# Layer 1 attention: a different PSUM bank and a later issue point for the previous pair's softmax sums, across the tensor and scalar engine programs

A Trainium2 kernel in raw Bass, reviewed for correctness before it was run.

## The reference

~~~python
import numpy as np
import jax
import jax.numpy as jnp
def _softmax(x, axis=-1):
    return jax.nn.softmax(x, axis=axis)
def _gelu(x):
    return jax.nn.gelu(x, approximate=True)
def _silu(x):
    return jax.nn.silu(x)
def _sigmoid(x):
    return jax.nn.sigmoid(x)
def _layernorm(x, axis=-1, eps=1e-5):
    m = jnp.mean(x, axis=axis, keepdims=True)
    v = jnp.var(x, axis=axis, keepdims=True)
    return (x - m) / jnp.sqrt(v + eps)
def _scatter_add(tgt, idx, src, axis=0):
    return tgt.at[idx].add(src)
def _segment_sum(src, seg, n):
    return jax.ops.segment_sum(src, seg, n)
kernel_name = 'mk_conv_seq_d2_conv_nchw512_80eca2'
def setup_inputs(seed: int = 0):
    np.random.seed(seed)
    _w = jnp.asarray
    def _rec_inputs():
        import jax
        import jax.numpy as jnp
        _gk = jax.random.key(seed)
        x = -0.0002928 + 1 * jax.random.normal(jax.random.fold_in(_gk, 1), (8, 512, 32, 32), jnp.float32)
        return x
    x = _rec_inputs()
    def _L0_conv_setup():
        import jax, jax.numpy as jnp
        import numpy as np
        B, C, H, W = (8, 512, 32, 32)
        HEADS = 8
        EPS = 1e-05
        def conv1x1(X, Wt, b):
            return jnp.einsum('co,bohw->bchw', Wt, X) + b[None, :, None, None]
        key = jax.random.key(seed)
        ks = jax.random.split(key, 9)
        s = 0.02
        f32 = jnp.float32
        return {'X': jax.random.normal(ks[0], (B, C, H, W), f32), 'Wq': jax.random.normal(ks[1], (C, C), f32) * s, 'bq': jnp.zeros((C,), f32), 'Wk': jax.random.normal(ks[2], (C, C), f32) * s, 'bk': jnp.zeros((C,), f32), 'Wv': jax.random.normal(ks[3], (C, C), f32) * s, 'bv': jnp.zeros((C,), f32), 'Wo': jax.random.normal(ks[4], (C, C), f32) * s, 'bo': jnp.zeros((C,), f32), 'gamma': jnp.ones((C,), f32), 'beta': jnp.zeros((C,), f32)}
    _L0_conv_all = _L0_conv_setup()
    _L0_conv_in = {k: v for k, v in _L0_conv_all.items() if k in ('Wq', 'bq', 'Wk', 'bk', 'Wv', 'bv', 'Wo', 'bo', 'gamma', 'beta', )}
    del _L0_conv_all
    def _L1_conv_setup():
        import jax, jax.numpy as jnp
        import numpy as np
        B, C, H, W = (8, 512, 32, 32)
        NUM_HEADS = 8
        NUM_GROUPS = 32
        EPS = 1e-05
        def _group_norm(x, gamma, beta):
            b, c, l = x.shape
            xg = x.reshape(b, NUM_GROUPS, c // NUM_GROUPS * l)
            mean = jnp.mean(xg, axis=-1, keepdims=True)
            var = jnp.var(xg, axis=-1, keepdims=True)
            xn = ((xg - mean) * jax.lax.rsqrt(var + EPS)).reshape(b, c, l)
            return xn * gamma[None, :, None] + beta[None, :, None]
        key = jax.random.key(seed)
        ks = jax.random.split(key, 7)
        x = jax.random.normal(ks[0], (B, C, H, W), dtype=jnp.float32)
        gamma = jnp.ones((C,), dtype=jnp.float32)
        beta = jnp.zeros((C,), dtype=jnp.float32)
        w_qkv = jax.random.normal(ks[1], (3 * C, C), dtype=jnp.float32) * (1.0 / np.sqrt(C))
        b_qkv = jax.random.normal(ks[2], (3 * C,), dtype=jnp.float32) * 0.01
        w_proj = jax.random.normal(ks[3], (C, C), dtype=jnp.float32) * (1.0 / np.sqrt(C))
        b_proj = jax.random.normal(ks[4], (C,), dtype=jnp.float32) * 0.01
        return {'x': x, 'gamma': gamma, 'beta': beta, 'w_qkv': w_qkv, 'b_qkv': b_qkv, 'w_proj': w_proj, 'b_proj': b_proj}
    _L1_conv_all = _L1_conv_setup()
    _L1_conv_in = {k: v for k, v in _L1_conv_all.items() if k in ('gamma', 'beta', 'w_qkv', 'b_qkv', 'w_proj', 'b_proj', )}
    del _L1_conv_all
    return {
        "x": x,
        "L0_conv_Wq": _L0_conv_in["Wq"],
        "L0_conv_bq": _L0_conv_in["bq"],
        "L0_conv_Wk": _L0_conv_in["Wk"],
        "L0_conv_bk": _L0_conv_in["bk"],
        "L0_conv_Wv": _L0_conv_in["Wv"],
        "L0_conv_bv": _L0_conv_in["bv"],
        "L0_conv_Wo": _L0_conv_in["Wo"],
        "L0_conv_bo": _L0_conv_in["bo"],
        "L0_conv_gamma": _L0_conv_in["gamma"],
        "L0_conv_beta": _L0_conv_in["beta"],
        "L1_conv_gamma": _L1_conv_in["gamma"],
        "L1_conv_beta": _L1_conv_in["beta"],
        "L1_conv_w_qkv": _L1_conv_in["w_qkv"],
        "L1_conv_b_qkv": _L1_conv_in["b_qkv"],
        "L1_conv_w_proj": _L1_conv_in["w_proj"],
        "L1_conv_b_proj": _L1_conv_in["b_proj"],
    }
def reference(x, L0_conv_Wq, L0_conv_bq, L0_conv_Wk, L0_conv_bk, L0_conv_Wv, L0_conv_bv, L0_conv_Wo, L0_conv_bo, L0_conv_gamma, L0_conv_beta, L1_conv_gamma, L1_conv_beta, L1_conv_w_qkv, L1_conv_b_qkv, L1_conv_w_proj, L1_conv_b_proj):
    import jax
    import jax.numpy as jnp
    def _L0_conv_ref(X, Wq, bq, Wk, bk, Wv, bv, Wo, bo, gamma, beta):
        import jax, jax.numpy as jnp
        import numpy as np
        B, C, H, W = (8, 512, 32, 32)
        HEADS = 8
        EPS = 1e-05
        def conv1x1(X, Wt, b):
            return jnp.einsum('co,bohw->bchw', Wt, X) + b[None, :, None, None]
        b, c, h, w = X.shape
        d = c // HEADS
        n = h * w
        K = conv1x1(X, Wq, bq).reshape(b, HEADS, d, n)
        Q = conv1x1(X, Wk, bk).reshape(b, HEADS, d, n)
        V = conv1x1(X, Wv, bv).reshape(b, HEADS, d, n)
        M = jnp.einsum('bhmn,bhen->bhme', K, V)
        Out = jnp.einsum('bhme,bhmn->bhen', M, Q)
        Out = Out.reshape(b, c, h, w)
        Out = conv1x1(Out, Wo, bo) + X
        mean = Out.mean(axis=(0, 2, 3), keepdims=True)
        var = Out.var(axis=(0, 2, 3), keepdims=True)
        Out = (Out - mean) * jax.lax.rsqrt(var + EPS)
        return Out * gamma[None, :, None, None] + beta[None, :, None, None]
    def _L1_conv_ref(x, gamma, beta, w_qkv, b_qkv, w_proj, b_proj):
        import jax, jax.numpy as jnp
        import numpy as np
        B, C, H, W = (8, 512, 32, 32)
        NUM_HEADS = 8
        NUM_GROUPS = 32
        EPS = 1e-05
        def _group_norm(x, gamma, beta):
            b, c, l = x.shape
            xg = x.reshape(b, NUM_GROUPS, c // NUM_GROUPS * l)
            mean = jnp.mean(xg, axis=-1, keepdims=True)
            var = jnp.var(xg, axis=-1, keepdims=True)
            xn = ((xg - mean) * jax.lax.rsqrt(var + EPS)).reshape(b, c, l)
            return xn * gamma[None, :, None] + beta[None, :, None]
        b, c, h, w = x.shape
        L = h * w
        xf = x.reshape(b, c, L)
        xn = _group_norm(xf, gamma, beta)
        qkv = jnp.einsum('oc,bcl->bol', w_qkv, xn) + b_qkv[None, :, None]
        ch = c // NUM_HEADS
        q, k, v = jnp.split(qkv, 3, axis=1)
        bh = b * NUM_HEADS
        q = q.reshape(bh, ch, L)
        k = k.reshape(bh, ch, L)
        v = v.reshape(bh, ch, L)
        scale = 1.0 / np.sqrt(np.sqrt(ch))
        weight = jnp.einsum('bct,bcs->bts', q * scale, k * scale)
        weight = jax.nn.softmax(weight.astype(jnp.float32), axis=-1).astype(q.dtype)
        a = jnp.einsum('bts,bcs->bct', weight, v)
        hid = a.reshape(b, c, L)
        hid = jnp.einsum('oc,bcl->bol', w_proj, hid) + b_proj[None, :, None]
        return (xf + hid).reshape(b, c, h, w)
    def _gn(v, G=32, eps=1e-5):
        B_, C_, H_, W_ = v.shape
        g = v.reshape(B_, G, C_ // G, H_, W_)
        m = jnp.mean(g, axis=(2, 3, 4), keepdims=True)
        s = jnp.var(g, axis=(2, 3, 4), keepdims=True)
        return ((g - m) / jnp.sqrt(s + eps)).reshape(v.shape)
    def _ln_c(v, eps=1e-6):
        m = jnp.mean(v, axis=1, keepdims=True)
        s = jnp.var(v, axis=1, keepdims=True)
        return (v - m) / jnp.sqrt(s + eps)
    def _ln_t(v, eps=1e-5):
        m = jnp.mean(v, axis=-1, keepdims=True)
        s = jnp.var(v, axis=-1, keepdims=True)
        return (v - m) / jnp.sqrt(s + eps)
    def _to_tokens(v):
        B_, C_, H_, W_ = v.shape
        return v.reshape(B_, C_, H_ * W_).transpose(0, 2, 1)
    def _from_tokens(t, like):
        B_, C_, H_, W_ = like.shape
        return t.transpose(0, 2, 1).reshape(B_, C_, H_, W_)
    x = _L0_conv_ref(x, L0_conv_Wq, L0_conv_bq, L0_conv_Wk, L0_conv_bk, L0_conv_Wv, L0_conv_bv, L0_conv_Wo, L0_conv_bo, L0_conv_gamma, L0_conv_beta)
    x = _L1_conv_ref(x, L1_conv_gamma, L1_conv_beta, L1_conv_w_qkv, L1_conv_b_qkv, L1_conv_w_proj, L1_conv_b_proj)
    return x
_drawn_inputs = setup_inputs
def setup_inputs(seed=0):
    import zlib
    import numpy as np
    out = dict(_drawn_inputs(seed))
    spreads = {'L0_conv_bq': (0.0, 0.1),
     'L0_conv_bk': (0.0, 0.1),
     'L0_conv_bv': (0.0, 0.1),
     'L0_conv_bo': (0.0, 0.8),
     'L0_conv_gamma': (1.0, 0.2),
     'L0_conv_beta': (0.0, 0.1),
     'L1_conv_gamma': (1.0, 0.2),
     'L1_conv_beta': (0.0, 0.1)}
    factors = {'L1_conv_b_qkv': 6.138, 'L1_conv_b_proj': 6.26}
    for name, (base, spread) in spreads.items():
        noise = np.random.default_rng([zlib.crc32(name.encode()), seed]).standard_normal(out[name].shape)
        drawn = base * np.exp(spread * noise) if base else spread * noise
        out[name] = jnp.asarray(drawn.astype(out[name].dtype))
    for name, factor in factors.items():
        out[name] = (out[name] * factor).astype(out[name].dtype)
    return out
~~~

## The kernel before

This version passed the check below.

Parts that the change does not touch are left out, as marked.

~~~python
from contextlib import ExitStack
import numpy as np
import concourse.bass as bass
from concourse import mybir
F32 = mybir.dt.float32
F32R = mybir.dt.float32r
ALU = mybir.AluOpType
ACT = mybir.ActivationFunctionType
AX_X = mybir.AxisListType.X
B, C, N = 8, 512, 1024
P = 128
HEADS = 8
D = C // HEADS
CT = C // P
NT = N // P
HALF = 512
NH = N // HALF
GROUPS = 32
GC = C // GROUPS
EPS = 1e-5
XT_SLOTS = 4
SLOTS = 3
GRAN = 16
HI, LO = 0, 1
THREE = ((HI, HI), (HI, LO), (LO, HI))
# ... lines 26 to 40 left out
def build(nc, x, wq_t, wv_t, wk, wo_t, bq0, bv0, bk0, bo0, gamma0, beta0, gamma1, beta1, w1, bqkv1, bproj1, out):
    y_dram = nc.dram_tensor("y_dram", [B, C, N], F32).ap()
    xn_dram = nc.dram_tensor("xn_dram", [B, P, 2, CT, N], F32R).ap()
    w1_dram = nc.dram_tensor("w1_dram", [GRAN, P, 2, CT, P], F32R).ap()
# ... lines 45 to 51 left out
    with ExitStack() as ctx:
        def sb(name, shape, dt):
            return ctx.enter_context(nc.sbuf_tensor(name, shape, dt))
        def sem(name):
            return ctx.enter_context(nc.semaphore(name))
        R_SIZE, A_SIZE = 265 * 128, 64 * 256
# ... lines 58 to 96 left out
        SMALL = 676
# ... lines 98 to 120 left out
        mask = sb("mask", [P, NT], F32)
        sums4 = sb("sums4", [P, HALF], F32)[:, :]
        k_raw = sb("k_raw", [P, P + HALF], F32)[:, :]
        k_hi = (u3, bq3)
        psum = [ctx.enter_context(nc.psum_tensor(f"psum{i}", [P, 2, HALF], F32)) for i in range(4)]
        def bank(i):
            return psum[i // 2][:, i % 2, :]
        w_loaded = [sem("w_loaded0"), sem("w_loaded1")]
        consts_loaded = sem("consts_loaded")
# ... lines 130 to 170 left out
        k_full = [sem("k_full0"), sem("k_full1")]
        k_free = [sem("k_free0"), sem("k_free1")]
        q_full = [sem("q_full0"), sem("q_full1")]
        q_free = [sem("q_free0"), sem("q_free1")]
        k_copied = sem("k_copied")
        k_step = sem("k_step")
        v_first_full, v_first_done = sem("v_first_full"), sem("v_first_done")
        sums_full, sums_copied = sem("sums_full"), sem("sums_copied")
        sums_inverted = sem("sums_inverted")
        quarters_inverted = sem("quarters_inverted")
# ... lines 181 to 209 left out
        G_S, T_S, U_S, A_S, SPLITS = NT, NT + CT, NT + 2 * CT, NT + 3 * CT, NT + 4 * CT
        G0 = [min(g, CT - 2) * P for g in range(CT)]
        AHEAD = 3
        U_STEPS = 5
        def ring_bank(t):
            return bank(4 + t % 4)
        def k_bank(half):
            return psum[2 * half][:, 1 - half]
        def max_copy(k):
            return mx[:, k % NH * HALF:(k % NH + 1) * HALF]
        def q_bank(half):
            return psum[3 - half][:, half]
        PAIRS = CT
        QK, MAXES = 2 * NH, NT * NH
        COPIED = tuple(range(3, MAXES - 2, 2))
        Q_OF, K_OF = 0, 1
        QK_ORDER = ((K_OF, 0), (K_OF, 1), (Q_OF, 0), (Q_OF, 1))
        K_STEPS, K_COPIES = 2, 3
        WORK0 = 2 * MAXES
        NEXT = 2 * MAXES
        WORK = PAIRS * NEXT + NT + CT * NH
# ... lines 231 to 236 left out
        FIRST_MADE = NH * CT
        STORED = CT // 2 * 2 * 16
        ONE = 1
        ADDS = 2 * (NT - 1) - 1
        PIECES = 2 * CT
        QUARTER = D // 2
        SPREAD = 2 * NH * 2 * 16
# ... lines 244 to 252 left out
        SCALE = 1.0 / float(np.sqrt(D))
        LAST_SUMS = ONE + (B * PAIRS - 1) * ADDS
# ... lines 255 to 276 left out
        def _(sp):
# ... lines 278 to 316 left out
            def load_y(tb, first=False):
                if not first:
                    sp.wait_ge(xn_stored[1], (tb - 1) * STORED)
                sp.dma_start(y_row, y_v[tb, :, 0]).then_inc(y_loaded[0], 16)
# ... lines 321 to 329 left out
            def spread(b, p):
                sp.wait_ge(quarters_inverted, (spreads(b, p) + 1) * CT)
                sp.wait_ge(o_normed, NORMED0 + (b * PAIRS + p) * NH)
                for k in range(2 * NH):
                    for r in range(2):
                        at = k // NH * D + r * QUARTER
                        sp.dma_start(recip[at:at + QUARTER, k % NH], sums4[k * QUARTER:(k + 1) * QUARTER]).then_inc(recip_spread, 16)
            load_y(1, True)
            sp.wait_ge(qk_hi_done, QK)
            load_stream(1, 4)
            def batch1(b, last, stage):
# ... lines 341 to 348 left out
                load_stream(0, 8)
                if not last:
                    for half in xn_stored:
                        sp.wait_ge(half, (b + 1) * STORED)
                    sp.dma_start(f(xn), f(xn_dram[b + 1])).then_inc(xn_loaded, 16)
                spread(b, 1)
                if not last:
                    sp.wait_ge(qk_hi_done, qk_used(b, 3))
                    load_stream(1, 10)
# ... lines 358 to 365 left out
                for o in range(CT):
                    sp.wait_ge(work_free, proj_used(b, proj_tiles(last).index((o, NH - 1)) + 1, last))
                    sp.dma_start(out_v[b, :, o], res32[:, o]).then_inc(out_stored[o // 2], 16)
                    if not last and o % 2:
                        load_stream(o // 2, 2 + o // 2 * 2)
            with sp.Fori(0, B - 2) as b:
# ... lines 372 to 454 left out
        def _(act):
            def hi(to, of):
                act.activation(to, of, ACT.Copy).then_inc(hi_done, 1)
            def w_hi(w):
                act.wait_ge(w_loaded[w % 2], 16 * (w // 2 + 1))
                act.activation((w_v, w_q, w_o, w_k)[w][:, HI], w32[:, w % 2], ACT.Copy).then_inc(w_hi_done, 1)
            def xt_hi(b, n, first=False):
                act.wait_ge(ring_full, b * RING0 + n + 1)
                if not first or n >= XT_SLOTS:
                    act.wait_ge(xt_used, b * NT + n - XT_SLOTS + 1)
                hi(xt[:, n % XT_SLOTS, HI], ring_bank(n))
            def batch(b, first, last):
                for n in range(0 if first else AHEAD, NT):
                    xt_hi(b, n, first)
                    if 3 <= n < 3 + CT:
                        if n == 3:
                            for h in range(NH):
                                act.wait_ge(x_loaded[h], b * 16 + 16)
                            if not first:
                                act.wait_ge(y_full, b * NH * CT)
                        act.activation(xs[:, HI, n - 3], x32[:, n - 3], ACT.Copy).then_inc(x_hi_done, 1)
                    if first and n in (3, 5):
                        w_hi(n // 2 - 1)
# ... lines 478 to 480 left out
                for i in range(2):
                    act.wait_ge(mirror_full, b * 4 + 2 * i + 1)
                    act.activation(*mirror(HI, i), ACT.Copy).then_inc(mirror_hi_done, 1)
                if first:
                    w_hi(2)
# ... lines 486 to 497 left out
                for h in range(NH):
                    act.wait_ge(y_stored[h], b * 16)
                    act.wait_ge(y_counted, b * NH * CT)
                    for o in range(CT):
                        act.wait_ge(y_full, b * NH * CT + h * CT + o + 1)
                        act.activation(y32[:, h, o], bank(o), ACT.Identity, bias=c_vec[:, o:o + 1]).then_inc(y_ready, 1)
                    if h == 0 and not last:
                        for n in range(AHEAD):
                            xt_hi(b + 1, n)
# ... lines 507 to 511 left out
            def norm_first(u):
                j, half = u % CT, u // CT
                cols = slice(half * HALF, (half + 1) * HALF)
                act.wait_ge(xn_made, u + 1)
                act.activation(xn[:, HI, j, cols], y_first[:, j, cols], ACT.Copy).then_inc(xn_hi_done, 1)
            def norm_row(tb, j, scale, bias):
                made = FIRST_MADE + (tb - 1) * CT + j + 1
                act.wait_ge(y_loaded[(0, 1, 1, 2)[j]], tb * 16)
                act.activation(raw[j], raw[j], ACT.Identity, scale=scale, bias=bias).then_inc(xn_made, 1)
                act.wait_ge(xn_made, made)
                if j >= 2:
                    act.wait_ge(xn_stored[j % 2], (tb - 1) * STORED + STORED // 2)
                act.activation(hi_slot[:, j % 2], raw[j], ACT.Copy).then_inc(xn_hi_done, 1)
            def q_hi(pair, par, i, made):
                half = QK_ORDER[i][1]
                act.wait_ge(q_full[half], made + 1)
                act.activation(q_hl[:, par, HI, half * HALF:(half + 1) * HALF], q_bank(half), ACT.Identity,
                               bias=bqkv_c[:, pair:pair + 1]).then_inc(qk_hi_done, 1)
            def k_copies(pair, i, made):
                half = QK_ORDER[i][1]
                ps = k_bank(half)
                act.wait_ge(k_full[half], made + 1)
                act.activation(k_hi[half], ps, ACT.Identity,
                               bias=bqkv_c[:, CT + pair:CT + pair + 1]).then_inc(qk_hi_done, 1)
                if half == 0:
                    if not isinstance(made, int):
                        act.wait_ge(k_free[1], made)
                    act.activation(k_raw[:, 0:P], ps[:, 0:P], ACT.Identity, scale=0.0, bias=nbk_c[:, pair:pair + 1])
                else:
                    act.wait_ge(k_free[0], made + 1)
                    act.wait_ge(k_copied, made * K_COPIES + 1)
                    act.activation(k_raw[:, 0:P], k_raw[:, HALF:HALF + P], ACT.Copy).then_inc(k_copied, 1)
                    act.wait_ge(k_copied, made * K_COPIES + 2)
                act.activation(k_raw[:, P:P + HALF], ps, ACT.Copy).then_inc(k_copied, 1)
            def qk_hi(pair, par, i, made):
                if QK_ORDER[i][0] == K_OF:
                    k_copies(pair, i, made)
                else:
                    q_hi(pair, par, i, made)
            def copy_sums(b, p):
                pairs = b * PAIRS + p
                act.wait_ge(sums_full, ONE + pairs + 1)
                if p == PAIRS - 1:
                    act.wait_ge(o_normed, NORMED0 + pairs * NH)
                    act.activation(recip, psum[1][:, :, :], ACT.Copy).then_inc(sums_copied, 1)
                else:
                    act.wait_ge(recip_spread, ONE + spreads(b, p) * SPREAD)
                    act.activation(sums4, psum[1][:, 0], ACT.Copy).then_inc(sums_copied, 1)
            def copy_max(pairs, m):
                k = COPIED.index(m)
                act.wait_ge(work_full, work.pair(m))
                act.wait_ge(max_reduced, NH + pairs * len(COPIED) + k - 1)
                act.activation(max_copy(k), psum[3][:, 1], ACT.Copy).then_inc(work_free, 1)
            def hid_hi(b, pair, h):
                cols = slice(h * HALF, (h + 1) * HALF)
                act.wait_ge(o_normed, NORMED0 + b * PAIRS * NH + pair * NH + h + 1)
                act.activation(hid[:, HI, pair, cols], o32s[:, pair % 2, cols], ACT.Identity,
                               bias=bqkv_c[:, 2 * CT + pair:2 * CT + pair + 1]).then_inc(hid_hi_done, 1)
            for i, (v, root) in enumerate(((bn_var, bn_scale), (gn_in, gn_tmp))):
                act.wait_ge(var_ready, i + 1)
                act.activation(root, v, ACT.Sqrt).then_inc(root_ready, 1)
            act.activation(unused, eye[:, 0:CT], ACT.Exp)
            act.sem_inc(probs_ready, ONE)
            act.sem_inc(o_ready, ONE)
            act.sem_inc(sums_copied, ONE)
            act.wait_ge(norm_ready, 1)
            for u in range(FIRST_MADE):
                norm_first(u)
            for i in range(QK):
                qk_hi(0, 0, i, 0)
            for i in range(NT):
                act.wait_ge(v_first_full, i + 1)
                act.activation(v_t[:, i], bank(i % CT), ACT.Copy).then_inc(v_first_done, 1)
                if i % 2:
                    norm_row(1, i // 2, xn_scale[:, i // 2, 1:2], xn_bias[:, i // 2, 1:2])
            def batch1(b, last, stage):
                work.start(b)
                for p in range(PAIRS):
                    more = p < PAIRS - 1 or not last
                    par, pairs = (p + 1) % 2, b * PAIRS + p
                    for i in range(QK):
                        if more:
                            qk_hi((p + 1) % PAIRS, par, i, pairs + 1)
                        if p and i == 2:
                            copy_sums(b, p - 1)
                        if p >= 2 and i == 2:
                            for h in range(NH):
                                hid_hi(b, p - 2, h)
                    for i in range(NT):
                        before = slot_row(i)
                        if more and 2 * i - 1 in COPIED:
                            copy_max(pairs, 2 * i - 1)
                        for half in range(NH):
                            cols = slice(half * HALF, (half + 1) * HALF)
                            act.wait_ge(scores_full, pairs * 2 * NT + 2 * i + half + 1)
                            if i < SLOTS and p == 0:
                                if i == 0 and half == 0:
                                    act.wait_ge(pv_done, ONE + pairs * NT)
                                    act.wait_ge(sum_step, ONE + pairs * ADDS)
                                    act.wait_ge(end_added, ONE + pairs)
                                if i < NH and half == 0:
                                    act.wait_ge(out_stored[i], ONE + b * CT // 2 * 16)
                                if i == SLOTS - 1 and half == 0:
                                    for stored in xn_stored:
                                        act.wait_ge(stored, (b if last else b + 1) * STORED)
                            elif i < SLOTS:
                                if half == 0:
                                    act.wait_ge(pv_done, ONE + (pairs - 1) * NT + before + 1)
                                if before == NT - 1 and half == 1:
                                    act.wait_ge(end_added, ONE + pairs)
                                else:
                                    act.wait_ge(sum_step, ONE + (pairs - 1) * ADDS + 2 * (before - 1) + half + 1)
                            else:
                                if half == 0:
                                    act.wait_ge(pv_done, ONE + pairs * NT + before + 1)
                                if more:
                                    act.wait_ge(sum_step, ONE + pairs * ADDS + 2 * (max(before, 1) - 1) + half + 1)
                                else:
                                    act.wait_ge((sum_step, last_sums)[half], (LAST_SUMS, 0)[half] + max(before, 1))
                            act.activation(probs[:, i % SLOTS, :, cols], psum[half][:, :, :], ACT.Exp,
                                           scale=SCALE).then_inc(probs_ready, 1)
                        if p and not more and i in (4, 5):
                            hid_hi(b, p - 1, i - 4)
                    if more:
                        work.skip(MAXES)
                    act.wait_ge(hid_lo_done, ONE + pairs * NH)
                    act.wait_ge(pv_done, ONE + (pairs + 1) * NT)
                    act.activation(o32s[:, p % 2], psum[2][:, :, :].rearrange("p a n -> p (a n)"), ACT.Copy).then_inc(o_ready, 1)
                if not last:
                    for h in range(NH):
                        hid_hi(b, PAIRS - 2, h)
                def norm_rows(js):
                    for j in js:
                        norm_row(b + 2, j, next_norm[:, 0, j:j + 1], next_norm[:, 1, j:j + 1])
                if stage:
                    act.wait_ge(sum_step, ONE + (b * PAIRS + PAIRS - 1) * ADDS + 2 * (2 * SLOTS - 1))
                    act.wait_ge(next_norm_ready, 2 * b + 2)
                    norm_rows(range(1))
                if not last:
                    copy_sums(b, PAIRS - 1)
                for h in range(NH):
                    hid_hi(b, PAIRS - 1, h)
                act.wait_ge(res_loaded, (b + 1) * 16)
                for o in range(CT):
                    act.activation(res32[:, o], res32[:, o], ACT.Identity, scale=bn_scale[:, o:o + 1],
                                   bias=res_bias[:, o:o + 1]).then_inc(res_scaled, 1)
                if stage:
                    norm_rows(range(1, CT))
            with nc.Fori(0, B - 2, engines=[act.engine], hint_back_edge=True) as b:
                batch1(b, False, True)
            batch1(B - 2, False, False)
            batch1(B - 1, True, False)
        @block.vector
        def _(dve):
            def split_w(w):
                to = (w_v, w_q, w_o, w_k)[w]
                dve.wait_ge(w_hi_done, w + 1)
                dve.tensor_tensor(to[:, LO], w32[:, w % 2], f(to[:, HI]), ALU.subtract).then_inc(w_lo_done, 1)
            dve.wait_ge(consts_ready, 1)
            FIRST, STEPS = 4, 2 * CT + 1
            def lo(to, of, hi_part):
                dve.tensor_tensor(to, of, f(hi_part), ALU.subtract).then_inc(lo_done, 1)
            def xt_lo(b, n):
                dve.wait_ge(hi_done, b * SPLITS + n + 1)
                to = xt[:, n % XT_SLOTS]
                lo(to[:, LO], ring_bank(n), to[:, HI])
# ... lines 678 to 680 left out
            def batch(b, first, last):
# ... lines 682 to 718 left out
                for o in range(CT):
                    dve.wait_ge(ring_full, b * RING0 + T0 + o + 1)
                    if not first or o >= 2:
                        dve.wait_ge(lo_done, b * SPLITS + (T_S + o - 1 if o >= 2 else 0))
                    dve.scalar_tensor_tensor(out=stage32[:, o % 2], in0=bias_rows[:, 1], scalar=s_col[:, o:o + 1],
# ... lines 724 to 778 left out
                for h in range(NH):
                    for o in range(CT):
# ... lines 781 to 785 left out
                        dve.bn_stats(to, y32[:, h, o]).then_inc(y_counted, 1)
                    if h == 0 and not last:
                        for n in range(AHEAD):
                            xt_lo(b + 1, n)
# ... lines 790 to 848 left out
            def k_steps(par, i, made):
# ... lines 850 to 858 left out
                dve.wait_ge(k_step, count + 2)
                dve.tensor_tensor(lo, ps, old, ALU.subtract).then_inc(k_free[half], 1)
            def qk_lo(pair, par, i, made):
                if QK_ORDER[i][0] == K_OF:
# ... lines 863 to 865 left out
            def max_tile(m):
                half, tile = m // NT, m % NT
                dve.wait_ge(work_full, work.pair(m))
                dve.reduce_max(max2[:, :, tile, half], psum[3][:, :, :], AX_X).then_inc(work_free, 2)
            def first_head_max(m):
                half, tile = m // NT, m % NT
                dve.wait_ge(work_full, work.pair(m))
                dve.reduce_max(max2[:, 0, tile, half:half + 1], psum[3][:, 0], AX_X).then_inc(work_free, 1)
            def copied_max(m):
                half, tile = m // NT, m % NT
# ... lines 876 to 882 left out
            def max_rows(pairs):
                dve.wait_ge(turn_full, pairs + 1)
                dve.wait_ge(scores_full, pairs * 2 * NT)
                dve.tensor_tensor(mx.rearrange("p (j t) -> p j t", j=NT), psum[0][:, 0, 0:P].unsqueeze(1).to_broadcast([P, NT, P]),
                                  mask[:, :].unsqueeze(2).to_broadcast([P, NT, P]), ALU.mult).then_inc(turn_read, 1)
            def v_tile(b, i):
# ... lines 889 to 893 left out
            def invert_sums(b, p, first, n):
                pairs = b * PAIRS + p
                if first == 0:
                    dve.wait_ge(sums_copied, ONE + pairs + 1)
                for piece in range(first, first + n):
                    if p == PAIRS - 1:
                        part = recip[:, piece // CT, piece % CT * P:(piece % CT + 1) * P]
                        dve.reciprocal(part, part).then_inc(sums_inverted, 1)
                    else:
                        part = sums4[:, piece * P:(piece + 1) * P]
                        dve.reciprocal(part, part).then_inc(quarters_inverted, 1)
            def invert_last(h):
                pairs = (B - 1) * PAIRS + PAIRS - 1
                if h == 0:
                    dve.wait_ge(sums_full, ONE + pairs + 1)
                    dve.wait_ge(o_normed, NORMED0 + pairs * NH)
                dve.reciprocal(recip[:, h], psum[1][:, h]).then_inc(sums_inverted, CT)
            def normalise(b, p, h):
                pairs = b * PAIRS + p
# ... lines 913 to 962 left out
            def batch1(b, last, stage):
                work.start(b)
                for p in range(PAIRS):
                    more = p < PAIRS - 1 or not last
                    par, pairs = (p + 1) % 2, b * PAIRS + p
                    def next_qk(i):
                        if more:
                            qk_lo((p + 1) % PAIRS, par, i, pairs + 1)
                    max_rows(pairs)
# ... lines 972 to 980 left out
                    if p == 0 and stage:
                        dve.wait_ge(xn_hi_done, FIRST_MADE + (b + 1) * CT)
                        for i, of in enumerate((xn_scale, xn_bias)):
                            dve.tensor_copy(next_norm[:, i], of[:, :, bass.ds(b + 2, 1)].rearrange("p j a -> p (j a)")).then_inc(next_norm_ready, 1)
                    if more:
                        if p == 0:
                            dve.wait_ge(max_ready, pairs + 1)
# ... lines 988 to 1039 left out
        def _(pe):
# ... lines 1041 to 1044 left out
            def transpose_x(b, n, first=False):
                if n % (NT // NH) == 0:
                    pe.wait_ge(x_loaded[n // (NT // NH)], b * 16 + 16)
                if n >= 4 or not first:
                    pe.wait_ge(lo_done, b * SPLITS + n - 3)
                for j in range(CT):
# ... lines 1051 to 1068 left out
            def batch(b, first, last_batch):
                def gram(n):
                    pe.wait_ge(lo_done, b * SPLITS + n + 1)
                    for g in range(CT):
                        if n == 0 and not first:
                            pe.wait_ge(y_ready, b * NH * CT - CT + g + 1)
                        for i, (w, m) in enumerate(THREE):
# ... lines 1076 to 1164 left out
                four_tiles(bank, b * SPLITS + A_S, c_read, lambda w, j, o: a_s[:, w, j, o * P:(o + 1) * P],
                           lambda m, j: xs[:, m, j, 0:HALF], y_full)
                if not last_batch:
                    for n in range(AHEAD):
                        transpose_x(b + 1, n)
# ... lines 1170 to 1179 left out
                pe.wait_ge(gn_moved, i + 1)
                pe.matmul(bank(6 + i)[:, 0:CT * B], group_avg, of.rearrange("p j b -> p (j b)"),
                          start=True, stop=True).then_inc(gn_averaged, 1)
            work = Tally()
            def next_tile():
                n, ps = work.next()
                if work.started or work.n > 2:
                    pe.wait_ge(work_free, n - 2)
                return ps
            def qk_tile(slot, i, before=lambda j: None):
                of, half = QK_ORDER[i]
                cols = slice(half * HALF, (half + 1) * HALF)
                to = (q_bank, k_bank)[of](half)
                for j in range(CT):
                    before(j)
                    for k, (w, m) in enumerate(THREE):
                        last = pe.matmul(to, w_s[:, slot, of, w, j], xn[:, m, j, cols], start=(j == 0 and k == 0),
                                         stop=(j == CT - 1 and k == 2))
                last.then_inc((q_full, k_full)[of][half], 1)
            def max_tile(par, m):
                half, tile = m // NT, m % NT
                n = work.next_pair()
                if work.started or m:
                    pe.wait_ge(work_free, n - 2)
                for h in range(2):
                    rows_ = slice(h * D, (h + 1) * D)
                    last = pe.matmul(psum[3][:, h], q_hl[rows_, par, HI, tile * P:(tile + 1) * P],
                                     k_hi[half][rows_, :], start=True, stop=True)
                last.then_inc(work_full, 2)
            def max_turn(pairs):
                pe.wait_ge(max_ready, pairs + 1)
                pe.transpose(psum[0][:, 0, 0:P], max_cols.rearrange("p h t -> p (h t)"), eye).then_inc(turn_full, 1)
            def v_tile(i):
                product(next_tile(), [(xn[:, m, j, i * P:(i + 1) * P], w_v1[:, :, w, j])
                                      for j in range(CT) for w, m in THREE]).then_inc(work_full, 1)
            def scores(pairs, par, i, more):
                keys = slice(i * P, (i + 1) * P)
                for half in range(NH):
                    cols = slice(half * HALF, (half + 1) * HALF)
                    pe.wait_ge(probs_ready, ONE + pairs * 2 * NT + (2 * (i - 1) + half + 1 if i else 0))
                    if i == 0 and half == 0:
                        pe.wait_ge(turn_read, pairs + 1)
                        if more:
                            pe.wait_ge(k_free[0], pairs + 2)
                    if i == 0 and half == 1:
                        pe.wait_ge(sums_copied, ONE + pairs)
                    terms = [(k_hl[:, par, k, keys], q_hl[:, par, q, cols]) for k, q in ((HI, HI), (LO, HI), (HI, LO))]
                    if i == 0:
                        terms.append((ones_r, mx[:, cols]))
                    for t, (k, q) in enumerate(terms):
                        for h in range(2):
                            rows_ = slice(h * D, (h + 1) * D)
                            last = pe.matmul(psum[half][:, h], k[rows_], q[rows_], start=(i == 0 and t == 0),
                                             stop=(t == len(terms) - 1), skip_group_check=(i > 0))
                    last.then_inc(scores_full, 1)
            def weigh(b, p, i, more):
                pairs = b * PAIRS + p
                for half in range(NH):
                    pe.wait_ge(probs_ready, ONE + pairs * 2 * NT + 2 * i + half + 1)
                    if i == 0 and half == 0:
                        pe.wait_ge(o_ready, ONE + pairs)
                        if more:
                            pe.wait_ge(k_free[1], pairs + 2)
                            pe.wait_ge(q_free[1], pairs + 2)
                    for h in range(2):
                        head = slice((2 * p + h) * D, (2 * p + h + 1) * D)
                        last = pe.matmul(psum[2][h * D:(h + 1) * D, half], v_t[:, i, head],
                                         probs[:, i % SLOTS, h, half * HALF:(half + 1) * HALF], start=(i == 0), stop=(i == NT - 1))
                last.then_inc(pv_done, 1)
            def sums(pairs, quarters=None, last=False):
                wide = quarters is None
                pe.wait_ge(probs_ready, ONE + (pairs + 1) * 2 * NT)
                if last:
                    pe.wait_ge(sum_step, LAST_SUMS + NT - 1)
                    pe.wait_ge(last_sums, NT - 1)
                else:
                    pe.wait_ge(sum_step, ONE + (pairs + 1) * ADDS)
                    pe.wait_ge(end_added, ONE + pairs + 1)
                for k in range(2 * NH):
                    h, half = k // NH, k % NH
                    to = psum[1][h * D:(h + 1) * D, half] if wide else quarters[k * QUARTER:(k + 1) * QUARTER]
                    done = pe.matmul(to, ones64[:, 0:D if wide else QUARTER], p_sum[:, h, half * HALF:(half + 1) * HALF],
                                     start=True, stop=True)
                done.then_inc(sums_full, 1)
            pe.sem_inc(pv_done, ONE)
            pe.sem_inc(sums_full, ONE)
            pe.wait_ge(pads_ready, 1)
            pe.wait_ge(ws_loaded[1], 16)
            for i in range(QK):
                half = QK_ORDER[i][1]
                qk_tile(1, i, lambda j: pe.wait_ge(xn_lo_done, half * CT + j + 1))
            pe.wait_ge(wv1_loaded, 16)
            rows_made = 0
            for i in range(NT):
                if i >= CT:
                    pe.wait_ge(v_first_done, i - CT + 1)
                elif i == 1:
                    pe.wait_ge(k_free[0], 1)
                for j in range(CT):
                    for k, (w, m) in enumerate(THREE):
                        last = pe.matmul(bank(i % CT), xn[:, m, j, i * P:(i + 1) * P], w_v1[:, :, w, j],
                                         start=(j == 0 and k == 0), stop=(j == CT - 1 and k == 2))
                    if j == CT - 1:
                        last.then_inc(v_first_full, 1)
                    if j % 2:
                        if i == 0 and j == 1:
                            pe.wait_ge(qk_hi_done, QK)
                            pe.wait_ge(q_free[0], 1)
                        max_tile(0, rows_made)
                        rows_made += 1
            assert rows_made == MAXES
            pe.wait_ge(v_first_done, NT)
            def batch1(b, last):
                work.start(b)
                loads = b * ((PAIRS + 2) // 2)
                for p in range(PAIRS):
                    more = p < PAIRS - 1 or not last
                    par, pairs = p % 2, b * PAIRS + p
                    def next_qk(i):
                        if more:
                            if i == 0:
                                slot = p % 2
                                pe.wait_ge(ws_loaded[slot], (loads + p // 2 + 1 + slot) * 16)
                                if p == PAIRS - 1:
                                    pe.wait_ge(xn_loaded, (b + 1) * 16)
                            if i == 1:
                                pe.wait_ge(o_ready, ONE + pairs)
                            if i == 2:
                                pe.wait_ge(work_free, work.upto())
                            qk_tile(p % 2, i)
                    made = [0]
                    def next_max():
                        m = made[0]
                        made[0] += 1
                        if more:
                            if m == 0:
                                pe.wait_ge(qk_hi_done, (pairs + 2) * QK - 1)
                                pe.wait_ge(q_free[0], pairs + 2)
                            if m == 1:
                                pe.wait_ge(qk_hi_done, (pairs + 2) * QK)
                            max_tile(1 - par, m)
                    if p:
                        next_qk(0)
                    max_turn(pairs)
                    if not p:
                        next_qk(0)
                    next_qk(1)
                    next_qk(2)
                    if p:
                        sums(pairs - 1, psum[1][:, 0])
                    next_qk(3)
                    next_max()
                    for i in range(NT):
                        scores(pairs, par, i, more)
                        next_max()
                        if i:
                            weigh(b, p, i - 1, more)
                            next_max()
                    weigh(b, p, NT - 1, more)
                    assert made[0] == MAXES
                if last:
                    sums(b * PAIRS + PAIRS - 1, last=True)
                else:
                    for i in range(NT):
                        v_tile(i)
                        if i == 1:
                            sums(b * PAIRS + PAIRS - 1)
                for t, (o, half) in enumerate(proj_tiles(last)):
                    cols = slice(half * HALF, (half + 1) * HALF)
                    slot, piece = o // 2, o % 2
                    if o == 0:
                        pe.wait_ge(hid_lo_done, HID0 + (b + 1) * PAIRS * NH - (NH - 1 - half))
                    if half == 0 and piece == 0:
                        n_load = (loads + 3 + slot) - (1 if last and slot else 0)
                        pe.wait_ge(ws_loaded[slot], n_load * 16)
                    product(next_tile(), [(w_s[:, slot, piece, w, j], hid[:, m, j, cols])
                                          for j in range(CT) for w, m in THREE]).then_inc(work_full, 1)
            with nc.Fori(0, B - 1, engines=[pe.engine], hint_back_edge=True) as b:
                batch1(b, False)
            batch1(B - 1, True)
def kernel(**inputs):
    import numpy as _np
    import concourse.bacc as _bacc
    from concourse import mybir as _mybir
    from concourse.bass_utils import run_bass_kernel_spmd as _run
    a = {k: _np.asarray(v) for k, v in inputs.items()}
    qkv, proj = a["L1_conv_w_qkv"], a["L1_conv_w_proj"]
    order = [qkv[i * C + p * P:i * C + (p + 1) * P] for p in range(CT) for i in range(2)]
    order += [proj[p * P:(p + 1) * P] for p in range(CT)]
    order += [qkv[2 * C + p * P:2 * C + (p + 1) * P] for p in range(CT)]
    w1 = _np.stack([w.T.reshape(CT, P, P).transpose(1, 0, 2) for w in order])
    host = {
        "x": a["x"].reshape(B, C, N),
        "wq_t": a["L0_conv_Wq"].T, "wv_t": a["L0_conv_Wv"].T, "wk": a["L0_conv_Wk"], "wo_t": a["L0_conv_Wo"].T,
        "bq0": a["L0_conv_bq"], "bv0": a["L0_conv_bv"], "bk0": a["L0_conv_bk"], "bo0": a["L0_conv_bo"],
        "gamma0": a["L0_conv_gamma"], "beta0": a["L0_conv_beta"],
        "gamma1": a["L1_conv_gamma"], "beta1": a["L1_conv_beta"],
        "w1": w1, "bqkv1": a["L1_conv_b_qkv"], "bproj1": a["L1_conv_b_proj"],
    }
    nc = _bacc.Bacc("TRN2", target_bir_lowering=False, num_devices=1)
    arrays, args = {}, []
    for name, v in host.items():
        v = _np.ascontiguousarray(v)
        arrays[name] = v
        args.append(nc.dram_tensor(name, v.shape, _mybir.dt.from_np(v.dtype), kind="ExternalInput").ap())
    args.append(nc.dram_tensor("out", (B, C, N), F32, kind="ExternalOutput").ap())
# ... lines 1386 to 1389 left out
~~~

## The change

The softmax denominators of the previous head pair move from a score bank, `psum[1][:, 0]`, to a bank of the attention output, `psum[2][:, 0]`. The second half of the first score tile then no longer has to wait for `sums_copied`. Where another pair follows, the sums matmuls and their ScalarE copy are issued after the first score tile and its exponentials, so that both engines reach the exponentials sooner. The `sums_copied` wait moves to the first `weigh`, which is the next writer of that bank.

~~~diff
--- before.py
+++ after.py
@@ -555,9 +555,9 @@
                     act.wait_ge(o_normed, NORMED0 + pairs * NH)
                     act.activation(recip, psum[1][:, :, :], ACT.Copy).then_inc(sums_copied, 1)
                 else:
                     act.wait_ge(recip_spread, ONE + spreads(b, p) * SPREAD)
-                    act.activation(sums4, psum[1][:, 0], ACT.Copy).then_inc(sums_copied, 1)
+                    act.activation(sums4, psum[2][:, 0], ACT.Copy).then_inc(sums_copied, 1)
             def copy_max(pairs, m):
                 k = COPIED.index(m)
                 act.wait_ge(work_full, work.pair(m))
                 act.wait_ge(max_reduced, NH + pairs * len(COPIED) + k - 1)
@@ -591,9 +591,9 @@
                     par, pairs = (p + 1) % 2, b * PAIRS + p
                     for i in range(QK):
                         if more:
                             qk_hi((p + 1) % PAIRS, par, i, pairs + 1)
-                        if p and i == 2:
+                        if p and not more and i == 2:
                             copy_sums(b, p - 1)
                         if p >= 2 and i == 2:
                             for h in range(NH):
                                 hid_hi(b, p - 2, h)
@@ -629,8 +629,10 @@
                                 else:
                                     act.wait_ge((sum_step, last_sums)[half], (LAST_SUMS, 0)[half] + max(before, 1))
                             act.activation(probs[:, i % SLOTS, :, cols], psum[half][:, :, :], ACT.Exp,
                                            scale=SCALE).then_inc(probs_ready, 1)
+                        if p and more and i == 0:
+                            copy_sums(b, p - 1)
                         if p and not more and i in (4, 5):
                             hid_hi(b, p - 1, i - 4)
                     if more:
                         work.skip(MAXES)
@@ -1220,10 +1222,8 @@
                     if i == 0 and half == 0:
                         pe.wait_ge(turn_read, pairs + 1)
                         if more:
                             pe.wait_ge(k_free[0], pairs + 2)
-                    if i == 0 and half == 1:
-                        pe.wait_ge(sums_copied, ONE + pairs)
                     terms = [(k_hl[:, par, k, keys], q_hl[:, par, q, cols]) for k, q in ((HI, HI), (LO, HI), (HI, LO))]
                     if i == 0:
                         terms.append((ones_r, mx[:, cols]))
                     for t, (k, q) in enumerate(terms):
@@ -1240,8 +1240,9 @@
                         pe.wait_ge(o_ready, ONE + pairs)
                         if more:
                             pe.wait_ge(k_free[1], pairs + 2)
                             pe.wait_ge(q_free[1], pairs + 2)
+                        pe.wait_ge(sums_copied, ONE + pairs)
                     for h in range(2):
                         head = slice((2 * p + h) * D, (2 * p + h + 1) * D)
                         last = pe.matmul(psum[2][h * D:(h + 1) * D, half], v_t[:, i, head],
                                          probs[:, i % SLOTS, h, half * HALF:(half + 1) * HALF], start=(i == 0), stop=(i == NT - 1))
@@ -1324,14 +1325,17 @@
                     if not p:
                         next_qk(0)
                     next_qk(1)
                     next_qk(2)
-                    if p:
-                        sums(pairs - 1, psum[1][:, 0])
+                    if p and not more:
+                        sums(pairs - 1, psum[2][:, 0])
                     next_qk(3)
                     next_max()
                     for i in range(NT):
                         scores(pairs, par, i, more)
+                        if p and more and i == 0:
+                            pe.wait_ge(k_free[1], pairs + 2)
+                            sums(pairs - 1, psum[2][:, 0])
                         next_max()
                         if i:
                             weigh(b, p, i - 1, more)
                             next_max()
~~~

## The check

The check is the build for the chip, then a run in the instruction-level simulator with its race detector on. The run must end, and the outputs must be finite and agree with the reference within bounds. The ways it can end:

A. it passes
B. a data race: two accesses to the same memory (SBUF, PSUM or DRAM) that nothing orders, a PSUM bank conflict among them
C. a semaphore race: a wait that different increments can meet, or an increment or clear that is not ordered with a wait and can change what the wait sees
D. deadlock or hang: instructions wait on each other for ever, whether the build finds the cycle, the simulator stops, or the run times out
E. NaN or inf turns up in an output or on the way
F. wrong values: finite, but they differ from the reference by more than the check allows
G. a read of memory that was never written or still holds another tile's data, or an access out of bounds
H. the build refuses the kernel: no space, an operand or instruction that the hardware rules do not allow, or a check of the builder such as low-precision accumulation
I. the chip stops the program with an error

## The review, before the run

**Users of `psum[2][:, 0]`.** Four things now share this bank:
- the attention output from `weigh`, read by ScalarE in the copy that increments `o_ready`;
- the K tile of half 1, since `k_bank(1)` is `psum[2][:, 0]`;
- the quarter sums;
- the next `weigh`.

**Pairs with `more` true, p = 1..3.** PE passes `pe.wait_ge(o_ready, ONE + pairs)` in `next_qk(1)` before the K tile overwrites the old output. It then waits `k_free[1], pairs + 2` before `sums(pairs - 1, psum[2][:, 0])`. The next `weigh` waits `sums_copied, ONE + pairs`, the count that the copy for pair `pairs - 1` produces. Write, read and rewrite are ordered.

**Last batch, p = 3, `more` false.** Here `sums` stays at its old place but now writes `psum[2][:, 0]`. `next_qk(1)` does nothing, because its whole body is under `if more`, so its `o_ready` wait is absent.

With b = 7 and p = 3, `pairs` is 31. After the last `weigh` of pair 30, PE waits only for:
- `max_ready` ≥ 32 in `max_turn`;
- `probs_ready` ≥ `ONE + 31 * 2 * NT`, `sum_step` ≥ `ONE + 31 * ADDS` and `end_added` ≥ `ONE + 31` in `sums`.

The last three say that pair 30's exponentials and probability additions are finished. The first concerns maxima whose tiles were issued before that last `weigh`. None says that ScalarE has copied pair 30's output.

That copy, `act.activation(o32s[:, p % 2], psum[2]...)`, starts only after `pv_done` and reads 1024 columns. By the ScalarE cost on the Trainium skill page "VectorE: DVE Perf Modes" this takes about (172 + 1024)/1.2, or roughly 1 µs. The last probability addition can run during the last `weigh`, so PE can reach `sums` with the copy still in flight.

The `o_ready, ONE + 31` wait stands in `weigh(…, 0, …)`, after the sums matmuls. The old destination `psum[1][:, 0]` was safe there because `probs_ready` covers its reader. The new one leaves a PE write unordered with a ScalarE read of the same bank and quadrants. The Trainium skill page "PSUM — Partial Sum Buffer" calls that overlap a collision. Any undetected overlap would also damage pair 30's output. The hidden VectorE lines are unlikely to supply the order, since normalising pair 30 needs these very sums.

**The removed wait at p = 0.** The wide sums of the previous batch sit in `psum[1]`, and `scores` half 1 no longer waits for their copy. The order survives by another route. The projection waits for the last pair's `hid_lo_done`, which follows `hid_hi`, which follows `copy_sums` on ScalarE.

**Deadlock.** ScalarE now reaches `copy_sums` after both exponentials of row 0. Those need `scores(0)`, which needs `turn_read`, `k_free[0]` and, through `next_max`, `q_free[0]`. `sums` also needs `k_free[1]`. A cycle would require VectorE to wait for `sums_copied` before its third `next_qk`. The old order, with the sums after `next_qk(2)`, makes that unlikely, but those lines are not shown. `hid_hi(b, p - 2, h)` now precedes `copy_sums(b, p - 1)` and needs pair p − 2 normalised without waiting for the new sums. That is probable and also not visible.

**Counts.** There is still one `sums_full` per pair and, except for the last pair of the last batch, one `sums_copied`. The two `if` conditions on each engine are complementary, so nothing is issued twice or skipped.

**Accumulation groups.** The four sums matmuls go to four separate 32-row quadrants with `start=True`. No group is open in `psum[2]` at either issue point. Score groups live in other banks.

**Shapes and numerics.** The source is still [128, 512], copied into `sums4`. `p_sum` is read before `scores(1)` is issued, so the following pair's first row addition cannot yet have its input.

The least trusted place is `if p and not more: sums(pairs - 1, psum[2][:, 0])`.

A 6%, B 78%, C 1%, D 9%, E 1%, F 3%, G 1%, H 0.5%, I 0.5%.

Forecast: B

## The result

The version failed with a data race.

~~~text
PsumBankConflict: PSUM bank conflict (core 0): PE WRITE(psum2) and the earlier Activation READ(psum2) both use PSUM bank 4, partitions 0-31, and nothing orders them: the earlier instruction is Activation instruction #1468 and engine PE is only synchronized with Activation instructions through #1467. Two engines may not access one 2048-byte PSUM bank within the same 32-partition quadrant at the same time, reads included and whether or not their bytes overlap (here partitions 0-127 on Activation and 0-31 on PE): the bank is one single-ported RAM per partition and the hardware does not arbitrate. On trn2 the NEFF runs to completion and NRT reports TRAINIUM_NC_ERROR_TYPE_PSUM_COLLISION (NRT_EXEC_COMPLETED_WITH_ERR, code 1004), a colliding read can return corrupted data and a colliding Activation or DVE write is mostly dropped; measured for every pairing of a PE write, an Activation read or write and a DVE read or write in one block, clean across quadrants and across banks. Order the two with a semaphore wait, or put them on different banks. (neuron-cc's scheduler fences such pairs, in a pass concourse does not run; Tile serializes the accesses to each PSUM bank.)
Prior Instruction I-3385 : ACT Activation wait:S[pv_done]>=249 out=[dt.float32@a_all_set+13312:[[16384, 128], [1, 1024]]] in=[dt.float32@psum2_set:[[1024, 128], [1, 1024]], 0, 1, 0] func=ActivationFunctionType.Copy  update:S[o_ready]++1
Current Instruction I-10116 :  PE Matmult wait:S[end_added]>=32 out=[dt.float32@psum2_set:[[1024, 32], [1, 512]]] in=[dt.float32@a_all_set+11264:[[16384, 128], [1, 512]], dt.float32@small_set+128:[[676, 128], [1, 32]]] start_tensor_calc=True stop_tensor_calc=True tile_size=(128, 32) tile_position=(0, 0) 
~~~

## The repair

A later version passed the same check. Against the failing version:

~~~diff
--- before.py
+++ after.py
@@ -1321,18 +1321,19 @@
                             max_tile(1 - par, m)
                     if p:
                         next_qk(0)
                     max_turn(pairs)
                     if not p:
                         next_qk(0)
                     next_qk(1)
                     next_qk(2)
                     if p and not more:
+                        pe.wait_ge(o_ready, ONE + pairs)
                         sums(pairs - 1, psum[2][:, 0])
                     next_qk(3)
                     next_max()
                     for i in range(NT):
                         scores(pairs, par, i, more)
                         if p and more and i == 0:
                             pe.wait_ge(k_free[1], pairs + 2)
                             sums(pairs - 1, psum[2][:, 0])
                         next_max()
~~~

## Why

**The instructions in the message.** The earlier one is ScalarE's copy of a finished pair's attention output: `act.activation(o32s[:, p % 2], psum[2][:, :, :].rearrange("p a n -> p (a n)"), ACT.Copy).then_inc(o_ready, 1)`. It carries `S[pv_done]>=249`. The code waits for `ONE + (pairs + 1) * NT`, so 1 + 8 · (pairs + 1) = 249 gives pair 30, which is b = 7, p = 2.

The later one is a PE matmul carrying `S[end_added]>=32`. In `sums` that wait is `ONE + pairs + 1`, so its argument is 30. The call is `sums(pairs - 1, psum[2][:, 0])` with `pairs` = 31, which is b = 7, p = 3. Partitions 0-31 with 32 output rows are its k = 0 quarter. Bank 4 is `psum[2][:, 0]`.

**Why nothing orders them.** Pair 31 is the last pair of the last batch, the only trip with `p and not more`. The changed code keeps the sums at their old place there but sends them to `psum[2][:, 0]`. Between the last `weigh` of pair 30 and these matmuls, PE waits for `max_ready`, `probs_ready` ≥ 497, `sum_step` and `end_added` ≥ 32. The `probs_ready` wait covers pair 30's last exponential, which comes before the copy in ScalarE's program. The tool agrees: PE is synchronized only through #1467, and the copy is #1468.

The signal for the copy is `o_ready` ≥ `ONE + 31` = 32. PE has that wait in two places. In `next_qk(1)` it sits under `if more`, so it is skipped here. In `weigh` at i = 0 it comes after the sums.

For p = 1, 2 and 3 with `more` true, `next_qk(1)` does take the wait before the sums. The old destination, `psum[1][:, 0]`, needed no such wait, because the last ScalarE reader of that bank was an exponential and `probs_ready` covers it.

**The repair.** The one added line, `pe.wait_ge(o_ready, ONE + pairs)`, stands directly before `sums(pairs - 1, psum[2][:, 0])` in the `not more` branch. It requires 32: the initial `ONE` plus 31 copies, pair 30's being the last. The copy increments on completion, so the read is finished before PE writes. This is a cure, because it supplies the missing order between reader and writer.

The later version passed with everything else in the change kept. The removed `sums_copied` wait in `scores`, the same wait moved into `weigh`, and the later issue point of `sums` and `copy_sums` where `more` holds therefore have nothing to do with the failure.

**Not settled.** The message reports missing order. It does not say whether the two accesses overlapped in simulated time, or whether the outputs of the failing version would have left the bounds.

## On a chip

It could do harm on a chip, since the matmul overwrites the very bytes ScalarE is copying out as pair 30's output, and an access in the same cycle is also a bank collision. The Trainium skill page "PSUM — Partial Sum Buffer" says the hardware does not arbitrate: the run ends with status 1004 and colliding reads mostly return wrong data. Whether the two would meet in time on a given chip run is not shown.

## The review in hindsight

The review named the fault and its letter. The deciding step was to split the trips by `more` and list which waits really run on the last pair: "`next_qk(1)` does nothing, because its whole body is under `if more`, so its `o_ready` wait is absent." It then took each remaining PE wait with numbers for pair 31 and asked whether any covered the output copy. It found that the one which does, in `weigh`, comes after the sums. The tool named the same copy and the same `sums` call.

Its deadlock doubts about `copy_sums` and `hid_hi` were marked as resting on lines left out. The repaired version keeps those parts and passes, so they were harmless. No real flaw shows in the argument.

## What to carry to other kernels

When a result moves to another PSUM bank, list the last accesses, reads and writes, that other engines make to the new bank and find, on the writing engine and before the write, the wait that covers each of them. Waits that protected the old bank need not cover the users of the new one. Repeat this for each branch, the last trip above all: a wait inside an `if more` block vanishes exactly where no next item follows. A wait that an engine takes only after the write does not order the write.
